# A change to a kernel

A Trainium2 kernel in raw Bass. Each change is traced through the code before it is run; then its result is given, and at the end why.

## The inputs

The reference program's inputs, by name, type and shape:

~~~text
x: float32 [64, 3, 96, 96]
cls_tok: float32 [1, 1, 192]
L0_tok_W: float32 [192, 768]
L0_tok_b: float32 [192]
L0_attn_W_Q: float32 [12, 192, 64]
L0_attn_b_Q: float32 [12, 64]
L0_attn_W_K: float32 [12, 192, 64]
L0_attn_b_K: float32 [12, 64]
L0_attn_W_V: float32 [12, 192, 64]
L0_attn_b_V: float32 [12, 64]
L0_attn_W_O: float32 [12, 64, 192]
L0_attn_b_O: float32 [192]
L0_ffn_gate_w: float32 [192, 8]
L0_ffn_gate_b: float32 [8]
L0_ffn_w1: float32 [8, 192, 768]
L0_ffn_b1: float32 [8, 768]
L0_ffn_w2: float32 [8, 768, 192]
L0_ffn_b2: float32 [8, 192]
~~~

## The kernel

This version passes the check below. Parts that the changes do not touch are left out, as marked.

~~~python
import concourse.bass as bass
from concourse import mybir
from contextlib import ExitStack
def vit_tower_kernel(nc, x, cls_tok, tok_w, tok_b, w_q, b_q, w_k, b_k, w_v, b_v, w_o, b_o,
                     gate_w, gate_b, w1, b1, w2, b2, out):
    fp32, bf16 = mybir.dt.float32, mybir.dt.bfloat16
    fp32r = mybir.dt.float32r
    i32, u32 = mybir.dt.int32, mybir.dt.uint32
    ALU = mybir.AluOpType
    ACT = mybir.ActivationFunctionType
    AX = mybir.AxisListType
    P = 128
    NI, C, IMG, _ = x.shape
    D, F_IN = tok_w.shape
    KER = 16
    STEP = IMG // KER
    T = STEP * STEP + 1
    H, _, DH = w_q.shape
    HD = H * DH
    E, _, F = w1.shape
    D1 = D - P
# ... lines 22 to 26 left out
    TT = G3 * T
    NT = -(-NI // G3)
    NIT = NT // 2
    NTOK = NI * T
    NPAD = NT * TT
    LAST = NTOK - (NT - 1) * TT
    HC = H // 2
    HB = 4
    NG = H // HB
    KH = F // P
    W2T = 2 * TT
    ROW = D + 2
    REGION = NTOK + P
# ... lines 40 to 44 left out
    assert NTILE % U == 0 and NT % 2 == 0 and ROWS_A * NI == P
# ... lines 46 to 50 left out
    queue = nc.dram_tensor("queue", [(E + 1) * REGION, ROW], fp32).ap()
    ctx = ExitStack()
    with ctx:
# ... lines 54 to 57 left out
        bank = [ctx.enter_context(nc.psum_tensor(f"bank{i}", [P, 512], fp32)) for i in range(8)]
        ident = sb("ident", [P, P])
# ... lines 60 to 65 left out
        idtab = sb("idtab", [P, NT])
# ... lines 67 to 72 left out
        assert 4 * NPAD <= 2 * E * F
        wo = sb("wo", [P, HC, D])
        gw0, gw1 = sb("gw0", [P, E]), sb("gw1", [D1 + 1, E])
# ... lines 76 to 83 left out
        w1bl = w1s[:, :].bitcast(fp32r)[0:D1 + 2, E * F:2 * E * F]
        assert XE + KF * D + 2 * D <= 2 * E * F
        WHI, WLO, WHH, WL1 = range(4)
        with nc.sbuf_tensor("wp", [P, 4, 3 * HD], fp32r) as wp:
            pass
        w2s = sb("w2s", [P, E, KH, D])
        assert 4 * 3 * HD <= E * KH * D
        b2s = sb("b2s", [P, E, D])
        slot0 = sb("slot0", [P, E])
        xq = [sb(f"xq{u}", [P, ROW]) for u in range(U)]
# ... lines 94 to 102 left out
        with ExitStack() as ca:
# ... lines 104 to 107 left out
            wraw0, wraw1 = sba("wraw0", [P, F_IN]), sba("wraw1", [D1, F_IN])
# ... lines 109 to 148 left out
            def _(sp):
# ... lines 150 to 165 left out
                for n, w in enumerate((w_q, w_k, w_v)):
# ... lines 167 to 169 left out
                    for r in range(2):
                        sp.dma_start(wraw[r * D1:(r + 1) * D1, 1, cols].rearrange("c (h e) -> c h e", h=H),
# ... lines 172 to 174 left out
                sp.dma_start(gw1[0:D1, :], gate_w[P:D, :]).then_inc(ld_small, 16)
                sp.dma_start(gw1[D1:D1 + 1, :], gate_b.rearrange("(a e) -> a e", a=1)).then_inc(ld_small, 16)
# ... lines 177 to 182 left out
                for g in range(GROUPS):
# ... lines 184 to 189 left out
                    if g == 1:
# ... lines 191 to 195 left out
                        sp.dma_start(wraw[D1:D1 + 2, 1, :], bqkv_split[:, :]).then_inc(bhl_in, 16)
# ... lines 197 to 203 left out
            def _(act):
# ... lines 205 to 207 left out
                for s in range(TILES_A + 3):
# ... lines 209 to 213 left out
                    if s == 2:
                        act.wait_ge(cls_full, 1)
                        act.wait_ge(const_pool, 5)
                        for part, rows, off in ((XHI, P, 0), (XH1, D1, P), (XHL, D1, P)):
                            last = nc.scalar.copy(xp[0:rows, part, 0:NTOK].rearrange("c (b t) -> c b t", t=T)[:, :, 0],
                                                  bank[7][0:rows, off:off + NI])
                        last.then_inc(xt_out, 1)
# ... lines 221 to 226 left out
                    if n >= 0:
                        g, pj = divmod(n, STEP)
                        act.wait_ge(lt_done, n + 1)
                        for part, rows, off in ((XHI, P, 0), (XH1, D1, P), (XHL, D1, P)):
                            last = nc.scalar.copy(columns(n, part, 0, rows),
                                                  bank[6 + n % 2][0:rows, off:off + P].rearrange("c (r b) -> c r b", r=ROWS_A))
                        last.then_inc(xt_out, 1)
                act.wait_ge(bhl_in, 16)
                nc.scalar.copy(wp[D1:D1 + 2, WL1, :], wraw[D1:D1 + 2, 1, :])
                act.wait_ge(w_acc0, 16)
            @block.gpsimd
            def _(pool):
                pool.memset(ident[:, :], 0.0).then_inc(pool_link, 1)
                pool.wait_ge(pool_link, 1)
                pool.affine_select(out=ident[:, :], in_=ident[:, :], compare_op=ALU.not_equal, fill=1.0,
# ... lines 242 to 245 left out
                pool.memset(xparts[0:D1, XH1, NTOK:NPAD], 0.0).then_inc(const_pool, 1)
                pool.wait_ge(const_pool, 4)
                pool.memset(xparts[D1:P, XH1, :], 1.0).then_inc(const_pool, 1)
# ... lines 249 to 284 left out
            def _(dve):
# ... lines 286 to 304 left out
                def low_tokens(n):
# ... lines 306 to 309 left out
                    nc.vector.tensor_tensor(columns(n, XHL, D1, P), src[0:D1, P:2 * P].rearrange("c (r b) -> c r b", r=ROWS_A),
                                            columns(n, XH1, 0, D1).bitcast(fp32), ALU.subtract).then_inc(xt_low, 1)
                for s in range(TILES_A + 4):
                    if s == 3:
# ... lines 314 to 316 left out
                        nc.vector.tensor_tensor(cls[D1:P, XHL, :], bank[7][0:D1, P:P + NI],
                                                cls[0:D1, XH1, :].bitcast(fp32), ALU.subtract).then_inc(xt_low, 1)
# ... lines 319 to 323 left out
                    if 0 <= m < 6:
                        dve.wait_ge(whi_done, m + 1)
                        cols = slice(m % 3 * HD, (m % 3 + 1) * HD)
                        rows = (P, D1)[m // 3]
                        nc.vector.tensor_tensor(wp[0:rows, (WLO, WL1)[m // 3], cols], wraw[0:rows, m // 3, cols],
                                                wp[0:rows, (WHI, WHH)[m // 3], cols].bitcast(fp32), ALU.subtract)
                    if s == 1:
# ... lines 331 to 337 left out
                        nc.vector.tensor_copy(identb[:, :], ident[0:TT, 0:TT])
                        nc.vector.tensor_copy(idtab[:, :], idtabi[:, :])
                        link(nc.vector.tensor_copy(iota8[:, :], iotai[:, :]))
                        nc.vector.tensor_scalar(slot0[:, :], iota8[:, :], float(REGION), None, ALU.mult).then_inc(const_dve, 1)
# ... lines 342 to 369 left out
            def _(pe):
                pe.wait_ge(const_pool, 1)
                pe.wait_ge(ld_tokw, 32)
                for k in range(KF):
                    nc.tensor.transpose(bank[k][:, 0:P], wraw0[:, k * P:(k + 1) * P], ident[:, :])
                    nc.tensor.transpose(bank[k][:, P:D], wraw1[:, k * P:(k + 1) * P], ident[0:D1, 0:D1]).then_inc(wt_full, 1)
                pe.wait_ge(wt_out, KF)
                for s in range(TILES_A + 3):
                    if s < TILES_A:
# ... lines 379 to 382 left out
                        for k in range(KF):
                            last = nc.tensor.transpose(bank[2 * (s % 2) + k // 4][:, (k % 4) * P:(k % 4 + 1) * P],
                                                       xc[s % 2][:, k * P:(k + 1) * P], ident[:, :])
                        last.then_inc(tr_done, 1)
                    if s == 2:
                        pe.wait_ge(cls_xn, 1)
                        nc.tensor.transpose(bank[7][:, 0:NI], clsn[:, 0:P], ident[0:NI, 0:NI])
                        nc.tensor.transpose(bank[7][0:D1, P:P + NI], clsn[:, P:D], ident[0:NI, 0:NI]).then_inc(cls_full, 1)
                    n = s - 1
                    if 0 <= n < TILES_A:
# ... lines 393 to 396 left out
                        for k in range(KF):
                            last = nc.tensor.matmul(bank[4 + n % 2][:, 0:D], pxt[n % 2][:, k, :], wtok[:, k, :],
                                                    start=(k == 0), stop=(k == KF - 1))
                        last.then_inc(emb_done, 1)
                    n = s - 3
                    if n >= 0:
# ... lines 403 to 405 left out
                        nc.tensor.transpose(bank[6 + n % 2][:, 0:P], xn[n % 2][:, 0:P], ident[:, :])
                        nc.tensor.transpose(bank[6 + n % 2][0:D1, P:2 * P], xn[n % 2][:, P:D], ident[:, :]).then_inc(lt_done, 1)
        PROJ_JOBS, ROT_JOBS, TAIL_JOBS = 5, 6, 6
        with ExitStack() as cb:
            def sbb(name, shape, dt=fp32):
                return cb.enter_context(nc.sbuf_tensor(name, shape, dt))
            def semb(name):
                return cb.enter_context(nc.semaphore(name))
# ... lines 414 to 420 left out
            zt = [sbb(f"zt{j}", [P, HC, TT]) for j in range(2)]
            hb = [sbb(f"hb{j}", [TT, D]) for j in range(2)]
            h2 = [sbb(f"h2{j}", [TT, D]) for j in range(2)]
            stb = [sbb(f"stb{j}", [TT, 6]) for j in range(2)]
# ... lines 425 to 431 stand in the diff
            mx8 = [sbb(f"mx8{j}", [TT, 8]) for j in range(2)]
            ix8 = [sbb(f"ix8{j}", [TT, 8], u32) for j in range(2)]
            ixf = [sbb(f"ixf{j}", [TT, 2]) for j in range(2)]
            msk = [sbb(f"msk{j}", [TT, 2, E]) for j in range(2)]
            mskb = [sbb(f"mskb{j}", [TT, E], bf16) for j in range(2)]
            dl = [sbb(f"dl{j}", [TT, 1]) for j in range(2)]
            el = [sbb(f"el{j}", [TT, 2]) for j in range(2)]
            s8 = [sbb(f"s8{j}", [TT, 3, E]) for j in range(2)]
            slf = [sbb(f"slf{j}", [TT, 2]) for j in range(2)]
            sli = [sbb(f"sli{j}", [TT, 2], u32) for j in range(2)]
            b1r = sbb("b1r", [P, E * F // P])
            b1hl = sbb("b1hl", [P, 2, E * F // P])
            padrow = sbb("padrow", [P, ROW])
            padid = sbb("padid", [P, 1], i32)
            cntf, cnti = sbb("cntf", [1, E]), sbb("cnti", [1, E], i32)
            tilef = sbb("tilef", [1, E])
            cum = [tilef] + [sbb(f"cum{n}", [1, E]) for n in range(1, 4)]
# ... lines 449 to 455 left out
            full = [semb(f"full{b}") for b in range(8)]
            free = [semb(f"free{b}") for b in range(8)]
            xs_ready, row1_done, p_done = semb("xs_ready"), semb("row1_done"), semb("p_done")
            even_done, scored, sub_done, exp_done = semb("even_done"), semb("scored"), semb("sub_done"), semb("exp_done")
            h2_done, mvb_done, rsb_done, xnb_done = semb("h2_done"), semb("mvb_done"), semb("rsb_done"), semb("xnb_done")
# ... lines 461 to 467 stand in the diff
            att_link, tail_link, pool_linkb = semb("att_link"), semb("tail_link"), semb("pool_link_b")
            ld_b1, b1_ready, b1_w, b1_in = semb("ld_b1"), semb("b1_ready"), semb("b1_w"), semb("b1_in")
# ... lines 470 to 475 stand in the diff
            def head_of(g, n):
                return 2 * n + g if g < 2 else 2 * HB + n
            def turn(i, jobs, k):
                return i * jobs + k
            block = cb.enter_context(nc.Block())
            @block.sync
            def _(sp):
                def load_hb(i, j, rows=TT):
                    sp.wait_ge(h2_done, i * 2 + (j + 1))
                    sp.dma_start(hb[j][0:rows, :], resid_rows[bass.ds(i * W2T + j * TT, rows), :]).then_inc(hb_in[j], 16)
                def store_h2(i, j, rows=TT):
                    sp.wait_ge(h2_done, i * 2 + (j + 3))
                    sp.dma_start(acc[bass.ds(i * W2T + j * TT, rows), :], h2[j][0:rows, :]).then_inc(acc_w[j], 16)
                for j in range(2):
                    sp.sem_inc(acc_w[j], 1)
# ... lines 491 to 494 left out
                sp.dma_start(w1b[0:D1, :, :], w1[:, P:D, :].rearrange("e c f -> c e f")).then_inc(ld_w1, 16)
                sp.dma_start(w1b[D1:P, :, :], w1[:, P:D, :].rearrange("e c f -> c e f")).then_inc(ld_w1, 16)
# ... lines 497 to 499 left out
                with sp.Fori(0, NIT - 2) as i:
# ... lines 501 to 503 left out
                store_h2(NIT - 2, 0)
                load_hb(NIT - 1, 0)
                store_h2(NIT - 2, 1)
                load_hb(NIT - 1, 1, LAST)
                sp.wait_ge(b1_w, 32)
                sp.wait_ge(hib_done, E)
                sp.dma_start(w1b[D1:D1 + 2, :, :].rearrange("a e f -> a (e f)"), b1_split[:, :]).then_inc(b1_in, 16)
                store_h2(NIT - 1, 0)
                store_h2(NIT - 1, 1, LAST)
                sp.wait_ge(pads, 1)
                sp.dma_start(queue[E * REGION:E * REGION + P, :], padrow[:, :]).then_inc(pad_w, 16)
                sp.wait_ge(tables, 1)
                for e in range(E // 2):
                    row = sp.value_load(padtab[0:1, e:e + 1], min_val=e * REGION, max_val=e * REGION + NTOK)
                    sp.dma_start(queue[bass.ds(row, P), :], padrow[:, :]).then_inc(pad_w, 16)
                sp.wait_ge(pad_w, 16 * (E // 2 + 1))
                sp.wait_ge(pad_w2, 16 * (E // 2))
                sp.wait_ge(tables, 2)
                for j in range(2):
                    sp.wait_ge(scat[j], 32 * NIT)
                row = sp.value_load(rowtab[0:1, 0:1], min_val=0, max_val=E * REGION)
                sp.dma_start(xq[0][:, :], queue[bass.ds(row, P), :]).then_inc(xq_in[0], 16)
                sp.wait_ge(b1_in, 16)
                for j in range(2):
                    sp.wait_ge(acc_w[j], 16 * NIT + 1)
            @block.gpsimd
            def _(pool):
                def copy_tokens(i):
                    nc.gpsimd.tensor_copy(xs[:, :, :], xp[:, :, bass.ds(i * W2T, W2T)]).then_inc(xs_ready, 1)
                def rstd(i, j):
                    pool.wait_ge(mvb_done, i * 2 + (j + 1))
                    settle(pool)
                    nc.gpsimd.tensor_scalar(veb[j][:, :], mvb[j][:, 1:2], EPS, None, ALU.add).then_inc(pool_linkb, 1)
                    pool.wait_ge(pool_linkb, i * 2 + (j + 1))
                    nc.gpsimd.tensor_tensor(rsb[j][:, :], veb[j][:, :], mhalf[0:TT, :], ALU.pow).then_inc(rsb_done, 1)
                def next_tokens(i):
# ... lines 540 to 604 stand in the diff
                    act.wait_ge(full[b], turn(i, jobs, k))
                    nc.scalar.copy(dst, src).then_inc(free[b], 1)
                def qk_out(i, n):
                    drain(i, n % 2, PROJ_JOBS, n // 2 + 1, qk[:, n, :, :].rearrange("p a t -> p (a t)"),
# ... lines 609 to 620 left out
                def x2_out(i, k, j):
                    act.wait_ge(full[7], turn(i, TAIL_JOBS, k))
                    nc.scalar.copy(x2t0[j][:, :], bank[7][:, 0:TT])
                    nc.scalar.copy(x2t1[j][0:D1, :], bank[7][0:D1, TT:2 * TT]).then_inc(free[7], 1)
                def gate_exp(i, j):
                    act.wait_ge(dl_done, i * 2 + (j + 1))
                    nc.scalar.activation(el[j][:, 0:1], dl[j][:, :], ACT.Exp).then_inc(el_done, 1)
# ... lines 628 to 631 left out
                def body(i, tail=True, fill=qk_out, then=lambda n: None):
                    if tail:
                        x2_out(i - 1, 1, 0)
                    probs(i, 0)
                    v_out(i, 0)
                    v_out(i, 1)
                    then(0)
                    pt_out(i, 5, 1, 0)
                    pt_out(i, 6, 1, 1)
                    fill(i + 1, 0)
                    pt_out(i, 5, 2, 2)
                    probs(i, 1)
                    zt_out(i, 6, 2, 0, 0, 4)
                    zt_out(i, 5, 3, 0, 4, 2)
                    if tail:
                        gate_exp(i - 1, 0)
                    fill(i + 1, 1)
                    fill(i + 1, 2)
                    if tail:
                        x2_out(i - 1, 3, 1)
                    fill(i + 1, 3)
                    fill(i + 1, 4)
                    pt_out(i, 6, 3, 0)
                    pt_out(i, 5, 4, 1)
                    if tail:
                        gate_exp(i - 1, 1)
                    fill(i + 1, 5)
                    pt_out(i, 6, 4, 2)
                    then(1)
                    zt_out(i, 6, 5, 1, 0, 4)
                    zt_out(i, 5, 6, 1, 4, 2)
                    then(2)
                for b in range(2):
                    act.sem_inc(free[b], 1)
                for n in range(HC):
                    qk_out(0, n)
                body(0, tail=False)
                with act.Fori(1, NIT - 1) as i:
                    body(i)
# ... lines 671 to 681 left out
                body(NIT - 1, fill=lambda i, n: high_b(n), then=then)
                x2_out(NIT - 1, 1, 0)
                high_a(5)
                high_a(6)
                x2_out(NIT - 1, 3, 1)
                gate_exp(NIT - 1, 0)
                high_a(7)
                gate_exp(NIT - 1, 1)
                act.wait_ge(pads, 1)
                act.wait_ge(tables, 1)
                for e in range(E // 2, E):
                    row = act.value_load(padtab[0:1, e:e + 1], min_val=e * REGION, max_val=e * REGION + NTOK)
                    act.dma_start(queue[bass.ds(row, P), :], padrow[:, :]).then_inc(pad_w2, 16)
                act.wait_ge(pad_w2, 16 * (E // 2))
            @block.vector
            def _(dve):
                ATT_LINKS, TAIL_LINKS = 6, 16
                count = {"att": 0, "tail": 0}
# ... lines 700 to 703 left out
                def link_tail(i, ins):
                    count["tail"] += 1
                    ins.then_inc(tail_link, 1)
                    dve.wait_ge(tail_link, i * TAIL_LINKS + count["tail"])
                def sub_max(i, j):
                    dve.wait_ge(scored, i * 2 + (j + 1))
                    for g in range(NG):
                        sv = bank[2 + g][0:TT, 0:HB * TT].rearrange("q (h k) -> q h k", h=HB)
                        last = nc.vector.reduce_max(mx[j][:, g * HB:(g + 1) * HB], sv, AX.X)
                    link_att(i, last)
                    for g in range(NG):
                        sv = bank[2 + g][0:TT, 0:HB * TT].rearrange("q (h k) -> q h k", h=HB)
                        mb = mx[j][:, g * HB:(g + 1) * HB].rearrange("q (h o) -> q h o", o=1).to_broadcast([TT, HB, TT])
                        last = nc.vector.tensor_tensor(pr[j][:, g * HB:(g + 1) * HB, :], sv, mb, ALU.subtract)
                    last.then_inc(sub_done, 1)
                def norm_probs(i, j):
                    dve.wait_ge(exp_done, i * 2 + (j + 1))
                    link_att(i, nc.vector.reduce_sum(rinv[j][:, :], pr[j][:, :, :], AX.X))
                    link_att(i, nc.vector.reciprocal(rinv[j][:, :], rinv[j][:, :]))
# ... lines 723 to 725 left out
                def o_out(i, b, k, j):
                    dve.wait_ge(full[b], turn(i, ROT_JOBS, k))
                    dve.wait_ge(hb_in[j], (i + 1) * 16)
                    dve.wait_ge(acc_w[j], i * 16 + 1)
                    nc.vector.tensor_tensor(h2[j][:, :], bank[b][0:TT, 0:D], hb[j][:, :], ALU.add).then_inc(free[b], 1)
                    dve.wait_ge(free[b], turn(i, ROT_JOBS, k + 1))
                    nc.vector.bn_stats(stb[j][:, :], h2[j][:, :]).then_inc(h2_done, 1)
# ... lines 733 to 743 stand in the diff
                    nc.vector.tensor_copy(lg[j][:, :], bank[7][0:TT, 0:E]).then_inc(free[7], 1)
                    dve.wait_ge(free[7], turn(i, TAIL_JOBS, k + 1))
                    settle(dve)
                    link_tail(i, nc.vector.max(mx8[j][:, :], lg[j][:, :]))
                    nc.vector.tensor_tensor(dl[j][:, :], mx8[j][:, 1:2], mx8[j][:, 0:1], ALU.subtract).then_inc(dl_done, 1)
                    link_tail(i, nc.vector.max_index(ix8[j][:, :], mx8[j][:, :], lg[j][:, :]))
                    link_tail(i, nc.vector.tensor_copy(ixf[j][:, :], ix8[j][:, 0:2]))
                    for n in range(2):
                        last = nc.vector.tensor_scalar(msk[j][:, n, :], iota8[0:TT, :], ixf[j][:, n:n + 1], None, ALU.is_equal)
                    link_tail(i, last)
                    nc.vector.tensor_tensor(mskb[j][:, :], msk[j][:, 0, :], msk[j][:, 1, :], ALU.add).then_inc(mask_done, 1)
                def slots(i, k, j):
                    dve.wait_ge(full[7], turn(i, TAIL_JOBS, k))
                    link_tail(i, nc.vector.tensor_tensor(s8[j][:, 0, :], bank[7][0:TT, 0:E], slot0[0:TT, :], ALU.add))
                    nc.vector.tensor_tensor(slot0[:, :], bank[7][:, E:2 * E], slot0[:, :], ALU.add).then_inc(free[7], 1)
                    for n in range(2):
                        last = nc.vector.tensor_tensor_reduce(out=s8[j][:, 1 + n, :], in0=msk[j][:, n, :], in1=s8[j][:, 0, :],
                                                              scale=1.0, scalar=0.0, op0=ALU.mult, op1=ALU.add,
                                                              accum_out=slf[j][:, n:n + 1])
# ... lines 763 to 773 stand in the diff
                    w = w1bl[0:D1, e * F:(e + 1) * F]
                    nc.vector.tensor_tensor(w, w1b[0:D1, e, :], w1bh[0:D1, e * F:(e + 1) * F].bitcast(fp32), ALU.subtract)
                def low_a(e):
                    dve.wait_ge(hia_done, e + 1)
                    w = w1al[:, e * F:(e + 1) * F]
                    nc.vector.tensor_tensor(w, w1a[:, e, :], w1ah[:, e * F:(e + 1) * F].bitcast(fp32), ALU.subtract)
                def low_parts(n0, n1):
                    for n in range(n0, n1):
                        if n < E:
# ... lines 783 to 792 stand in the diff
                    norm_probs(i, 0)
# ... lines 794 to 811 stand in the diff
                    assert count["att"] == ATT_LINKS
                def link(ins):
                    count["tables"] += 1
                    ins.then_inc(link_b, 1)
                    dve.wait_ge(link_b, count["tables"])
                def tables_out():
# ... lines 818 to 834 left out
                    link(nc.vector.scalar_tensor_tensor(rowf[:, :], et[:, :], float(REGION), rowf[:, :], ALU.mult, ALU.add))
# ... lines 836 to 838 left out
                for j in range(2):
                    nc.vector.memset(x2t1[j][D1:D1 + 1, :], 1.0).then_inc(row1_done, 1)
                count["tables"] = 0
                dve.sem_inc(sub_done, 1)
                dve.sem_inc(h2_done, 2)
                for b in (5, 6, 7):
                    dve.sem_inc(free[b], 1)
                dve.wait_ge(ld_b1, 16)
                link(nc.vector.tensor_copy(b1hl[:, 0, :].bitcast(fp32r), b1r[:, :]))
                nc.vector.tensor_tensor(b1hl[:, 1, :].bitcast(fp32r), b1r[:, :], b1hl[:, 0, :], ALU.subtract).then_inc(b1_ready, 1)
# ... lines 849 to 873 stand in the diff
            def _(pe):
                mm = nc.tensor.matmul
                def start(i, b, jobs, k):
                    pe.wait_ge(free[b], turn(i, jobs, k))
                def mm_parts(o, w, x, x_stationary):
                    steps = ((WHI, XHI, P), (WLO, XHI, P), (WHI, XLO, P), (WHH, XHL, P), (WL1, XH1, D1 + 2))
                    for n, (wn, xn_, rows) in enumerate(steps):
                        pair = (w(wn, rows), x(xn_, rows))
                        last = mm(o, *(pair[::-1] if x_stationary else pair), start=(n == 0), stop=(n == len(steps) - 1))
                    return last
                def qk_proj(i, c):
                    b, k = c % 2, c // 2 + 1
                    start(i, b, PROJ_JOBS, k)
                    for n in range(2):
                        o = bank[b][:, n * W2T:(n + 1) * W2T]
                        cols = slice(n * HD + c * P, n * HD + (c + 1) * P)
                        last = mm_parts(o, lambda part, rows: wp[0:rows, part, cols],
                                        lambda part, rows: xp[0:rows, part, bass.ds(i * W2T, W2T)], False)
                    last.then_inc(full[b], 1)
                def v_proj(i, j):
                    for b in range(2):
# ... lines 895 to 897 left out
                        mm_parts(o, lambda part, rows: wp[0:rows, part, cols],
                                 lambda part, rows: xs[0:rows, part, j * TT:(j + 1) * TT], True).then_inc(full[b], 1)
                def scores(i, j):
# ... lines 901 to 903 left out
                    def head(g, n):
                        h = head_of(g, n)
                        rows = slice(DH * (h % 2), DH * (h % 2 + 1))
                        q = qk[rows, h // 2, 0, j * TT:(j + 1) * TT]
                        k = qk[rows, h // 2, 1, j * TT:(j + 1) * TT]
# ... lines 909 to 917 left out
                    for n in range(HB):
                        last = head(1, n)
                    last.then_inc(scored, 1)
                def pt_job(i, b, k, j, g):
                    pe.wait_ge(p_done, i * 2 + (j + 1))
                    start(i, b, ROT_JOBS, k)
                    for n in range(HB):
                        last = nc.tensor.transpose(bank[b][0:TT, n * TT:(n + 1) * TT], pr[j][:, g * HB + n, :], ident[0:TT, 0:TT])
                    last.then_inc(full[b], 1)
                def pv_job(i, b, k, j, chunks, pt_turns):
# ... lines 928 to 930 left out
                    for m, c in enumerate(chunks):
                        for half in range(2):
                            h = 2 * c + half
                            g, n = (half, c) if h < 2 * HB else (2, h - 2 * HB)
                            last = mm(bank[b][DH * half:DH * (half + 1), m * TT:(m + 1) * TT], vs[j][:, h, :], pt[g][:, n, :],
                                      start=True, stop=True)
                    last.then_inc(full[b], 1)
                def o_job(i, b, k, j, zt_turns):
                    for zb, zk in zt_turns:
                        pe.wait_ge(free[zb], turn(i, ROT_JOBS, zk + 1))
                    start(i, b, ROT_JOBS, k)
# ... lines 942 to 952 stand in the diff
                    mm(bank[7][0:TT, 0:E], x2t1[j][:, :], gw1[:, :], start=False, stop=True).then_inc(full[7], 1)
                def rank_job(i, k, j, rows=TT):
                    pe.wait_ge(mask_done, i * 2 + (j + 1))
# ... lines 956 to 967 stand in the diff
                    if tail:
                        gate_job(i - 1, 2, 0)
                    scores(i, 1)
                    v_proj(i, 1)
                    pt_job(i, 5, 1, 0, 0)
                    pt_job(i, 6, 1, 0, 1)
                    if more:
# ... lines 975 to 977 left out
                    pe.wait_ge(free[1], turn(i, PROJ_JOBS, 5))
                    pv_job(i, 6, 2, 0, range(4), [(5, 1), (6, 1)])
                    pv_job(i, 5, 3, 0, range(4, HC), [(5, 2)])
                    if more:
# ... lines 982 to 988 stand in the diff
                        gate_job(i - 1, 4, 1)
                    if more:
                        qk_proj(i + 1, 4)
                    pt_job(i, 6, 3, 1, 0)
                    pt_job(i, 5, 4, 1, 1)
                    if tail:
                        rank_job(i - 1, 5, 0)
                    if more:
# ... lines 997 to 999 left out
                    if tail:
                        rank_job(i - 1, 6, 1)
                    pe.wait_ge(free[0], turn(i, PROJ_JOBS, 6))
                    pe.wait_ge(free[1], turn(i, PROJ_JOBS, 6))
                    pv_job(i, 6, 5, 1, range(4), [(6, 3), (5, 4)])
                    pv_job(i, 5, 6, 1, range(4, HC), [(6, 4)])
                pe.wait_ge(ld_small, 16 * 4)
# ... lines 1007 to 1021 stand in the diff
        with ExitStack() as cc:
            def sbc(name, shape, dt=fp32):
                return cc.enter_context(nc.sbuf_tensor(name, shape, dt))
            def semc(name):
                return cc.enter_context(nc.semaphore(name))
            idx = [sbc(f"idx{u}", [P, 1], u32) for u in range(U)]
# ... lines 1028 to 1030 left out
            xh1 = [sbc(f"xh1{u}", [D1 + 2, P], fp32r) for u in range(2)]
# ... lines 1032 to 1046 left out
            def _(sp):
                def load_rows(t, u):
                    row = sp.value_load(rowtab[0:1, bass.ds(t, 1)], min_val=0, max_val=E * REGION)
                    sp.dma_start(xq[u][:, :], queue[bass.ds(row, P), :]).then_inc(xq_in[u], 16)
                for u in range(1, U):
                    load_rows(u, u)
                with sp.Fori(0, NLOOP - 1) as i:
# ... lines 1054 to 1058 left out
            def _(pool):
                pool.sem_inc(added, U)
                with pool.Fori(0, NLOOP) as i:
                    for u in range(U):
                        pool.wait_ge(y_scaled, i * U + (u + 3))
                        pool.sem_inc(settled, 1)
                        nc.gpsimd.indirect_dma_start(
                            out=acc[:, :], out_offset=bass.IndirectOffsetOnAxis(idx[u][:, :], 0),
                            in_=yout[u][:, :], in_offset=None, bounds_check=NTOK + P - 1, oob_is_err=True,
                            compute_op=ALU.add).then_inc(sent[u], 16)
                        pool.wait_ge(sent[u], i * 16 + 16)
                        pool.sem_inc(added, 1)
            @block.scalar
            def _(act):
                def step(i, u):
                    t = i * U + u
                    act.wait_ge(h_full, t + 1)
                    for n in range(2):
                        last = nc.scalar.activation(hid[:, n * F // 2:(n + 1) * F // 2],
                                                    bank[1 + 2 * (u % 2) + n][:, 0:F // 2], ACT.Gelu)
                    last.then_inc(gelu_done, 1)
# ... lines 1080 to 1089 left out
                act.sem_inc(gelu_done, 1)
                act.sem_inc(y_scaled, 2)
                step(0, 0)
                def body(i, more=True):
                    for u in range(U):
                        rest(i, u)
                        if u < U - 1:
                            step(i, u + 1)
                        elif more:
                            step(i + 1, 0)
                        scale(i, u)
                with act.Fori(0, NLOOP - 1) as i:
                    body(i)
                body(NLOOP - 1, more=False)
            @block.vector
            def _(dve):
                LINKS = 2
                def rows_in(i, u):
# ... lines 1108 to 1111 left out
                    nc.vector.tensor_copy(xh1[v][0:D1, :], bank[0][0:D1, P:2 * P]).then_inc(link_c, 1)
                    nc.vector.tensor_copy(xhl[v][0:D1, :], bank[0][0:D1, P:2 * P]).then_inc(link_c, 1)
                    dve.wait_ge(link_c, t * LINKS + 2)
                    nc.vector.tensor_tensor(xl0[v][:, :], bank[0][:, 0:P], xh0[v][:, :].bitcast(fp32), ALU.subtract)
                    nc.vector.tensor_tensor(xhl[v][D1:P, :], bank[0][0:D1, P:2 * P], xh1[v][0:D1, :].bitcast(fp32),
# ... lines 1117 to 1124 left out
                def add_bias(i, u):
                    t = i * U + u
                    e = dve.value_load(exptab[0:1, bass.ds(t, 1)], min_val=0, max_val=E - 1)
                    dve.wait_ge(y_full, t + 1)
                    dve.wait_ge(y_scaled, t + 1)
                    nc.vector.tensor_tensor(ysum[u % 2][:, :], bank[7][:, 0:D],
                                            b2s[:, :, :].rearrange("p e d -> p (e d)")[:, bass.ds(e * D, D)],
                                            ALU.add).then_inc(y_added, 1)
                for v in range(2):
                    nc.vector.memset(xh1[v][D1:D1 + 2, :].bitcast(fp32), 1.0)
                dve.sem_inc(y_added, 1)
                dve.sem_inc(xt_ready, 1)
                rows_in(0, 0)
                rows_in(0, 1)
                def body(i, more=True):
                    for u in range(U):
                        rest(i, u)
                        if u < U - 2:
                            rows_in(i, u + 2)
                        elif more:
                            rows_in(i + 1, u + 2 - U)
                        add_bias(i, u)
                with dve.Fori(0, NLOOP - 1) as i:
                    body(i)
                body(NLOOP - 1, more=False)
            @block.tensor
            def _(pe):
                mm = nc.tensor.matmul
                w2_f = w2s[:, :, :, :].rearrange("p e k d -> p (e k d)")
                def transpose_rows(i, u):
# ... lines 1155 to 1157 left out
                    nc.tensor.transpose(bank[0][:, 0:P], xq[u][:, 0:P], ident[:, :])
                    nc.tensor.transpose(bank[0][0:D1, P:2 * P], xq[u][:, P:D], ident[:, :]).then_inc(xt_full, 1)
                def up(i, u, e):
# ... lines 1161 to 1163 left out
                    for n in range(2):
                        o = bank[1 + 2 * (u % 2) + n][:, 0:F // 2]
                        cols = bass.ds(e * F + n * F // 2, F // 2)
# ... lines 1167 to 1170 left out
                        last = mm(o, xh1[v][:, :], w1bl[:, cols], start=False, stop=True)
                    last.then_inc(h_full, 1)
                def transpose_hidden(i, u):
                    t = i * U + u
                    pe.wait_ge(gelu_done, t + 2)
                    for k in range(KH):
                        last = nc.tensor.transpose(bank[5 + k // 4][:, (k % 4) * P:(k % 4 + 1) * P],
                                                   hid[:, k * P:(k + 1) * P], ident[:, :])
                        if k in (3, KH - 1):
                            last.then_inc(ht_full, 1)
                def down(i, u, e):
# ... lines 1182 to 1185 left out
                    for k in range(KH):
                        last = mm(bank[7][:, 0:D], hidt[:, k, :], w2_f[:, bass.ds(e * (KH * D) + k * D, D)],
                                  start=(k == 0), stop=(k == KH - 1))
                    last.then_inc(y_full, 1)
                def expert(t):
                    return pe.value_load(exptab[0:1, bass.ds(t, 1)], min_val=0, max_val=E - 1)
                def body(i, more=True):
                    for u in range(U):
                        transpose_hidden(i, u)
                        if u < U - 2:
                            transpose_rows(i, u + 2)
                        elif more:
                            transpose_rows(i + 1, u + 2 - U)
                        if u < U - 1:
                            up(i, u + 1, expert(i * U + u + 1))
                        elif more:
                            up(i + 1, 0, expert((i + 1) * U))
                        down(i, u, expert(i * U + u))
# ... lines 1204 to 1207 left out
                with pe.Fori(0, NLOOP - 1) as i:
                    body(i)
                body(NLOOP - 1, more=False)
# ... lines 1211 to 1229 left out
~~~

## The check

Each version is built for the chip and then run in the instruction-level simulator with its race detector on. The run must end, and the outputs must be finite and agree with the reference within bounds. A version can fail by a data race, a semaphore race, a deadlock, NaN or inf, wrong values, a read of memory that it has not written, or a refusal by the build. The simulator fills memory that was never written with NaN and refuses most reads of bytes that still belong to an earlier tile.

## Change 1, to the kernel above

~~~diff
--- before.py
+++ after.py
@@ -425,7 +425,7 @@
             mvb = [sbb(f"mvb{j}", [TT, 2]) for j in range(2)]
             veb = [sbb(f"veb{j}", [TT, 1]) for j in range(2)]
             rsb = [sbb(f"rsb{j}", [TT, 1]) for j in range(2)]
-            xr = [[sbb(f"xr{j}{k}", [TT, ROW]) for k in range(2)] for j in range(2)]
+            xr = [[[sbb(f"xr{p}{j}{k}", [TT, ROW]) for k in range(2)] for j in range(2)] for p in range(2)]
             x2t0 = [sbb(f"x2t0{j}", [P, TT]) for j in range(2)]
             x2t1 = [sbb(f"x2t1{j}", [D1 + 1, TT]) for j in range(2)]
             lg = [sbb(f"lg{j}", [TT, E]) for j in range(2)]
@@ -461,7 +461,6 @@
             mask_done, dl_done, el_done = semb("mask_done"), semb("dl_done"), semb("el_done")
             slot_done, row_done = semb("slot_done"), semb("row_done")
             scat = [semb(f"scat{j}") for j in range(2)]
-            xr_free = [semb(f"xr_free{j}") for j in range(2)]
             settled = {e.engine: semb(f"settled{n}") for n, e in enumerate((nc.vector, nc.gpsimd))}
             hb_in = [semb(f"hb_in{j}") for j in range(2)]
             acc_w = [semb(f"acc_w{j}") for j in range(2)]
@@ -470,6 +469,8 @@
             iotas, pads, pad_w, link_b = semb("iotas"), semb("pads"), semb("pad_w"), semb("link_b")
             pad_w2 = semb("pad_w2")
             hia_done, hib_done = semb("hia_done"), semb("hib_done")
+            NPAIR = (NIT - 3) // 2
+            assert NIT % 2 == 1
             def settle(engine):
                 engine.sem_inc(settled[engine.engine], 1)
             POOL_LOW = 3
@@ -540,65 +541,60 @@
                     pool.wait_ge(full[1], turn(i, PROJ_JOBS, PROJ_JOBS))
                     settle(pool)
                     copy_tokens(i + 1)
-                def row_copies(i, j):
+                def row_copies(i, j, p):
                     pool.wait_ge(xnb_done, i * 2 + (j + 1))
                     settle(pool)
-                    nc.gpsimd.tensor_copy(xr[j][1][:, 0:D], xr[j][0][:, 0:D])
+                    nc.gpsimd.tensor_copy(xr[p][j][1][:, 0:D], xr[p][j][0][:, 0:D])
                     for k in range(2):
-                        last = nc.gpsimd.tensor_copy(xr[j][k][:, D + 1:D + 2], idtab[0:TT, bass.ds(i * 2 + j, 1)])
+                        last = nc.gpsimd.tensor_copy(xr[p][j][k][:, D + 1:D + 2], idtab[0:TT, bass.ds(i * 2 + j, 1)])
                     last.then_inc(row_done, 1)
-                def send_rows(i, j, rows=TT):
+                def send_rows(i, j, p, rows=TT):
                     pool.wait_ge(row_done, i * 2 + (j + 1))
                     pool.wait_ge(slot_done, i * 2 + (j + 1))
                     settle(pool)
                     for k in range(2):
                         nc.gpsimd.indirect_dma_start(
                             out=queue[:, :], out_offset=bass.IndirectOffsetOnAxis(sli[j][0:rows, k:k + 1], 0),
-                            in_=xr[j][k][0:rows, :], in_offset=None,
+                            in_=xr[p][j][k][0:rows, :], in_offset=None,
                             bounds_check=(E + 1) * REGION - 1, oob_is_err=True).then_inc(scat[j], 16)
                 def low_a(e):
                     pool.wait_ge(hia_done, e + 1)
                     w = w1al[:, e * F:(e + 1) * F]
                     nc.gpsimd.tensor_tensor(w, w1a[:, e, :], w1ah[:, e * F:(e + 1) * F].bitcast(fp32), ALU.subtract)
-                def rows_left(i, j):
-                    pool.wait_ge(scat[j], i * 32 + 32)
-                    pool.sem_inc(xr_free[j], 1)
-                def body(i, tail=True, more=True):
-                    if tail:
-                        row_copies(i - 1, 0)
+                def body(i, p, tail=True, more=True):
+                    if tail:
+                        row_copies(i - 1, 0, 1 - p)
                         rstd(i - 1, 1)
                     if more:
                         next_tokens(i)
                     if tail:
-                        row_copies(i - 1, 1)
-                        send_rows(i - 1, 0)
+                        row_copies(i - 1, 1, 1 - p)
+                        send_rows(i - 1, 0, 1 - p)
                     rstd(i, 0)
                     if tail:
-                        rows_left(i - 1, 0)
-                        send_rows(i - 1, 1)
-                        rows_left(i - 1, 1)
+                        send_rows(i - 1, 1, 1 - p)
                 copy_tokens(0)
-                for j in range(2):
-                    pool.sem_inc(xr_free[j], 1)
                 pool.iota(tii[:, :], pattern=[[1, NTILE]], base=0, channel_multiplier=0).then_inc(iotas, 1)
                 pool.memset(padrow[:, :], 0.0).then_inc(iotas, 1)
                 pool.iota(padid[:, :], pattern=[[0, 1]], base=NTOK, channel_multiplier=1).then_inc(iotas, 1)
                 pool.wait_ge(iotas, 3)
                 pool.tensor_copy(padrow[:, D + 1:D + 2], padid[:, :]).then_inc(pads, 1)
-                body(0, tail=False)
-                with pool.Fori(1, NIT - 1) as i:
-                    body(i)
-                body(NIT - 1, more=False)
-                row_copies(NIT - 1, 0)
+                body(0, 0, tail=False)
+                with pool.Fori(0, NPAIR) as n:
+                    body(n * 2 + 1, 1)
+                    body(n * 2 + 2, 0)
+                body(NIT - 2, (NIT - 2) % 2)
+                body(NIT - 1, (NIT - 1) % 2, more=False)
+                row_copies(NIT - 1, 0, (NIT - 1) % 2)
                 low_a(0)
                 rstd(NIT - 1, 1)
-                row_copies(NIT - 1, 1)
+                row_copies(NIT - 1, 1, (NIT - 1) % 2)
                 for e in range(1, POOL_LOW):
                     low_a(e)
-                send_rows(NIT - 1, 0)
-                send_rows(NIT - 1, 1, LAST)
+                send_rows(NIT - 1, 0, (NIT - 1) % 2)
+                send_rows(NIT - 1, 1, (NIT - 1) % 2, LAST)
                 for j in range(2):
-                    rows_left(NIT - 1, j)
+                    pool.wait_ge(scat[j], 32 * NIT)
             @block.scalar
             def _(act):
                 def drain(i, b, jobs, k, dst, src):
@@ -733,11 +729,12 @@
                     dve.wait_ge(h2_done, i * 2 + (j + 3))
                     settle(dve)
                     nc.vector.bn_aggr(mvb[j][:, :], stb[j][:, :]).then_inc(mvb_done, 1)
-                def norm(i, j):
+                def norm(i, j, p, reused=True):
                     dve.wait_ge(rsb_done, i * 2 + (j + 1))
                     dve.wait_ge(mvb_done, i * 2 + (j + 1))
-                    dve.wait_ge(xr_free[j], i + 1)
-                    nc.vector.tensor_scalar(xr[j][0][:, 0:D], h2[j][:, :], mvb[j][:, 0:1], rsb[j][:, 0:1],
+                    if reused:
+                        dve.wait_ge(scat[j], i * 32 - 32)
+                    nc.vector.tensor_scalar(xr[p][j][0][:, 0:D], h2[j][:, :], mvb[j][:, 0:1], rsb[j][:, 0:1],
                                             ALU.subtract, ALU.mult).then_inc(xnb_done, 1)
                 def route(i, k, j):
                     dve.wait_ge(full[7], turn(i, TAIL_JOBS, k))
@@ -763,11 +760,11 @@
                     link_tail(i, last)
                     dve.wait_ge(free[7], turn(i, TAIL_JOBS, k + 1))
                     nc.vector.tensor_copy(sli[j][:, :], slf[j][:, :])
-                def weights(i, j):
+                def weights(i, j, p):
                     dve.wait_ge(el_done, i * 2 + (j + 1))
                     link_tail(i, nc.vector.tensor_scalar(el[j][:, 1:2], el[j][:, 0:1], 1.0, None, ALU.add))
-                    link_tail(i, nc.vector.reciprocal(xr[j][0][:, D:D + 1], el[j][:, 1:2]))
-                    nc.vector.tensor_tensor(xr[j][1][:, D:D + 1], el[j][:, 0:1], xr[j][0][:, D:D + 1],
+                    link_tail(i, nc.vector.reciprocal(xr[p][j][0][:, D:D + 1], el[j][:, 1:2]))
+                    nc.vector.tensor_tensor(xr[p][j][1][:, D:D + 1], el[j][:, 0:1], xr[p][j][0][:, D:D + 1],
                                             ALU.mult).then_inc(slot_done, 1)
                 def low_b(e):
                     dve.wait_ge(hib_done, e + 1)
@@ -783,10 +780,10 @@
                             low_b(n)
                         else:
                             low_a(n - E + POOL_LOW)
-                def body(i, tail=True, low=None):
+                def body(i, p, tail=True, low=None, reused=True):
                     count["att"] = count["tail"] = 0
                     if tail:
-                        norm(i - 1, 0)
+                        norm(i - 1, 0, 1 - p, reused)
                     sub_max(i, 0)
                     if tail:
                         o_out(i - 1, 6, 6, 1)
@@ -794,18 +791,18 @@
                     sub_max(i, 1)
                     if tail:
                         route(i - 1, 2, 0)
-                        norm(i - 1, 1)
+                        norm(i - 1, 1, 1 - p, reused)
                     norm_probs(i, 1)
                     if tail:
                         route(i - 1, 4, 1)
                         slots(i - 1, 5, 0)
-                        weights(i - 1, 0)
+                        weights(i - 1, 0, 1 - p)
                     if low:
                         low(0, 2)
                     o_out(i, 5, 5, 0)
                     if tail:
                         slots(i - 1, 6, 1)
-                        weights(i - 1, 1)
+                        weights(i - 1, 1, 1 - p)
                         assert count["tail"] == TAIL_LINKS
                     if low:
                         low(2, 5)
@@ -849,25 +846,29 @@
                 dve.wait_ge(iotas, 1)
                 nc.vector.tensor_copy(tif[:, :], tii[:, :])
                 nc.vector.tensor_scalar(first[:, :], iota8[0:1, :], -float(REGION), float(P - 1), ALU.mult, ALU.add)
-                body(0, tail=False)
-                with dve.Fori(1, NIT - 1) as i:
-                    body(i)
-                body(NIT - 1, low=low_parts)
+                body(0, 0, tail=False)
+                body(1, 1, reused=False)
+                body(2, 0)
+                with dve.Fori(1, NPAIR) as n:
+                    body(n * 2 + 1, 1)
+                    body(n * 2 + 2, 0)
+                body(NIT - 2, (NIT - 2) % 2)
+                body(NIT - 1, (NIT - 1) % 2, low=low_parts)
                 last_tail = NIT - 1
                 count["tail"] = 0
-                norm(last_tail, 0)
+                norm(last_tail, 0, last_tail % 2)
                 low_parts(5, 9)
                 o_out(last_tail, 6, 6, 1)
                 route(last_tail, 2, 0)
                 low_parts(9, 10)
-                norm(last_tail, 1)
+                norm(last_tail, 1, last_tail % 2)
                 low_parts(10, 11)
                 route(last_tail, 4, 1)
                 slots(last_tail, 5, 0)
-                weights(last_tail, 0)
+                weights(last_tail, 0, last_tail % 2)
                 slots(last_tail, 6, 1)
                 nc.vector.tensor_copy(padtab[:, :], slot0[0:1, :]).then_inc(tables, 1)
-                weights(last_tail, 1)
+                weights(last_tail, 1, last_tail % 2)
                 tables_out()
                 low_parts(11, 13)
             @block.tensor
@@ -942,11 +943,11 @@
                     for c in range(HC):
                         last = mm(bank[b][0:TT, 0:D], zt[j][:, c, :], wo[:, c, :], start=(c == 0), stop=(c == HC - 1))
                     last.then_inc(full[b], 1)
-                def x2_job(i, k, j):
+                def x2_job(i, k, j, p):
                     pe.wait_ge(xnb_done, i * 2 + (j + 1))
                     start(i, 7, TAIL_JOBS, k)
-                    nc.tensor.transpose(bank[7][:, 0:TT], xr[j][0][:, 0:P], ident[0:TT, 0:TT])
-                    nc.tensor.transpose(bank[7][0:D1, TT:2 * TT], xr[j][0][:, P:D], ident[0:TT, 0:TT]).then_inc(full[7], 1)
+                    nc.tensor.transpose(bank[7][:, 0:TT], xr[p][j][0][:, 0:P], ident[0:TT, 0:TT])
+                    nc.tensor.transpose(bank[7][0:D1, TT:2 * TT], xr[p][j][0][:, P:D], ident[0:TT, 0:TT]).then_inc(full[7], 1)
                 def gate_job(i, k, j):
                     start(i, 7, TAIL_JOBS, k)
                     mm(bank[7][0:TT, 0:E], x2t0[j][:, :], gw0[:, :], start=True, stop=False)
@@ -956,12 +957,12 @@
                     start(i, 7, TAIL_JOBS, k)
                     mm(bank[7][0:TT, 0:E], tri[0:rows, :], mskb[j][0:rows, :], start=True, stop=True)
                     mm(bank[7][:, E:2 * E], onesb[0:rows, :], mskb[j][0:rows, :], start=True, stop=True).then_inc(full[7], 1)
-                def body(i, tail=True, more=True):
+                def body(i, p, tail=True, more=True):
                     pe.wait_ge(free[0], turn(i, PROJ_JOBS, 4))
                     pe.wait_ge(free[1], turn(i, PROJ_JOBS, 4))
                     scores(i, 0)
                     if tail:
-                        x2_job(i - 1, 1, 0)
+                        x2_job(i - 1, 1, 0, 1 - p)
                         o_job(i - 1, 6, 6, 1, [(6, 5), (5, 6)])
                     pe.wait_ge(xs_ready, i + 1)
                     v_proj(i, 0)
@@ -982,7 +983,7 @@
                         qk_proj(i + 1, 1)
                         qk_proj(i + 1, 2)
                     if tail:
-                        x2_job(i - 1, 3, 1)
+                        x2_job(i - 1, 3, 1, 1 - p)
                     if more:
                         qk_proj(i + 1, 3)
                     if tail:
@@ -1007,15 +1008,17 @@
                 for c in range(HC):
                     qk_proj(0, c)
                 pe.wait_ge(row1_done, 2)
-                body(0, tail=False)
-                with pe.Fori(1, NIT - 1) as i:
-                    body(i)
-                body(NIT - 1, more=False)
+                body(0, 0, tail=False)
+                with pe.Fori(0, NPAIR) as n:
+                    body(n * 2 + 1, 1)
+                    body(n * 2 + 2, 0)
+                body(NIT - 2, (NIT - 2) % 2)
+                body(NIT - 1, (NIT - 1) % 2, more=False)
                 last_tail = NIT - 1
                 o_job(last_tail, 6, 6, 1, [(6, 5), (5, 6)])
-                x2_job(last_tail, 1, 0)
+                x2_job(last_tail, 1, 0, last_tail % 2)
                 gate_job(last_tail, 2, 0)
-                x2_job(last_tail, 3, 1)
+                x2_job(last_tail, 3, 1, last_tail % 2)
                 gate_job(last_tail, 4, 1)
                 rank_job(last_tail, 5, 0)
                 rank_job(last_tail, 6, 1, LAST)
~~~

### Trace

1. Hunks in order.
- Hunk 1: `xr` gains an outer index, `xr[p][j][k]`. Four SBUF tensors `[TT, ROW]` become eight.
- Hunk 2: the semaphores `xr_free[j]` go.
- Hunk 3: `NPAIR = (NIT - 3) // 2` and `assert NIT % 2 == 1` arrive.
- Hunk 4, Pool: `row_copies` and `send_rows` take `p`. `rows_left` and its waits on `scat[j]` go, the loop handles pairs, and one final wait `scat[j] >= 32 * NIT` is added.
- Hunk 5, DVE: `norm` waits on `scat[j] >= i*32 - 32` in place of `xr_free[j] >= i + 1`, or on nothing when `reused=False`.
- Hunk 6: `weights` takes `p`. `slots`, which writes `sli[j]`, stays unchanged.
- Hunks 7 to 9: the DVE body passes `1 - p`. Tiles 0, 1 and 2 are peeled, then pairs, then two more.
- Hunks 10 to 13, PE: `x2_job` reads `xr[p][j][0]`, and its loop is paired.

2. Do the loops cover every tile with the right parity? Pool and PE run tile 0, then n = 0..NPAIR-1 giving tiles 1..2*NPAIR = NIT-3, then NIT-2 and NIT-1. DVE runs 0, 1, 2, then n = 1..NPAIR-1 giving 3..NIT-3, then the same two. With NIT = 11 as a trial value, NPAIR = 4: tiles 1..8, then 9 (p=1) and 10 (p=0). The asserted odd NIT makes the parity of NIT-2 equal 1. The ACT loop stays `act.Fori(1, NIT - 1)` and touches no `xr`. Coverage closes.

3. Do writers and readers name the same buffer? In body(i, p) the tail is i-1 with 1-p. Tile 1: `norm(0, 0, 0)`, `x2_job(0, 1, 0, 0)`, `row_copies(0, 0, 0)`, `send_rows(0, 0, 0)` and `weights(0, 0, 0)` all use `xr[0]`. Tile 2 uses `xr[1]` everywhere, and the last tail uses `last_tail % 2` everywhere.
Columns 0:D of k=0 come from `norm`, those of k=1 from `row_copies`. Column D comes from `weights`, and D+1 from `row_copies`. All are written before `send_rows` by `row_done` and `slot_done`. No unwritten byte is read.

4. Are the counts of the new wait right? Tail i reuses the buffer of tail i-2. Sends 0..i-2 give (i-1)*32, and the wait is `i * 32 - 32`. Tail 0 skips it, tail 1 waits for 0, tail 2 for 32, and tail 10 for 288. The arithmetic is right, provided that reaching the value means those particular sends have landed.

5. Does it? Formerly `rows_left(i - 1, 0)` stood on Pool after the send, so the next `send_rows` for that j was issued with nothing outstanding on `scat[j]`. Now Pool never waits on `scat` until the end.
Trace j=0. Pool body(1) issues send(0,0), two DMAs. Pool body(2) issues send(1,0) after `row_done` and `slot_done` for tile 1. `slot_done` follows `norm(1, 0)`, whose wait is `scat[0] >= 0`, always true. Four DMAs can therefore be in flight on `scat[0]`.
`norm(2, 0)` needs `rsb_done` of tile 2, from `rstd(2, 0)`, which Pool issues after `send_rows(1, 0, 1)`. So when DVE waits for 32, send(1,0) has already been issued, and its 32 increments may mix with those of send(0,0).
The Trainium skill's DMA page warns that two DMAs in flight sharing one semaphore let a threshold pass before the earlier has fully landed, and that issue order is not completion order. So `scat[0] >= 32` does not prove send(0,0) done, and `norm(2, 0)` overwrites `xr[0][0][0]`, which send(0,0) may still be reading. The same holds at every later tail and for j=1.

6. Which other buffers did `xr_free` protect? The DMA also takes its offsets from `sli[j]`, which has one copy per j. `slots(i, k, j)` writes it by `nc.vector.tensor_copy(sli[j][:, :], slf[j][:, :])`.
Before the change, `norm(i, j)` waited for `xr_free[j] >= i + 1`. Pool gave that only after `scat[j] >= 32*i`, so sends 0..i-1 had landed before slots(i) ran.
Now take i = 1, j = 0. DVE body(2) runs `norm(1, 0, 1)` with a wait for 0, then `route`, then `slots(1, 5, 0)`. Its printed waits are `full[7]`, `free[7]` and `tail_link`, besides the earlier `xnb`/`rsb` chain. None follows from completion of send(0,0).
Could Pool order cover it? `rsb_done` of tile 1 comes from `rstd(1, 0)`, placed after `send_rows(0, 0, 0)` in Pool's stream. That orders the issue, not the completion. For j=1, `rstd(1, 1)` in Pool body(2) likewise follows only the issue of send(0,1).
The Trainium skill says GpSimd cores build the descriptors, but not that the offset table is finished with once the next Pool instruction runs. Consecutive Pool instructions are no barrier between cores either. The offset read of send(0,0) and the DVE write for tile 1 stay unordered, with no semaphore between them.

7. Is `xr[1 - p]` itself safe from neighbours? PE reads `xr[p][j][0]` in `x2_job`. At tail 2 `xr[0]` is rewritten after tail 0's transposes, since `route(0, 2, 0)` waited on `full[7]`, which came from a gate job after `x2_out(0)`, which waited for that transpose. Pool's copies for tail 0 precede `rstd(1, 0)` on the queue, and `row_done` was awaited before send(0). This part closes.

8. Can anything deadlock? DVE waits only on sends already issued by Pool: `norm(2, 0)` needs send(0), whose requirements are `slot_done` 1 and `row_done` 1, both from DVE body(1) and Pool body(1). The final `pool.wait_ge(scat[j], 32 * NIT)` equals the total of all increments, and is unambiguous. No hang.

9. Space grows by 4*ROW*4 bytes per partition. The total cannot be formed from the printed lines, and operands keep their engines and memories.

10. Ranking. The `sli[j]` overwrite comes first: tail 1 writes it while send 0 has no completion edge to DVE, and no scat threshold above zero stands between them. The ambiguous `scat[j] >= 32` follows at tail 2. It could be reported as a semaphore race, and it also leaves `xr` unprotected. Both arise from removing `rows_left`. The forecast is a data race on the offset table, with a semaphore race on `scat` as the close alternative.

Verdict before the run: it fails with a data race (chance of passing: 8 in 100).

### Result

The version failed with a data race.

~~~text
RaceCondition: Single-core race (core 0)
WRITE(sli0) without proper synchronization with prior op READ(sli0) that updates scat0 to 16, but this WRITE only waited on scat0 >= 0.
Prior Instruction I-1428 :  PL DMACopy out=[dt.float32@queue_set:[[194, 22464], [1, 194]]] in=[dt.float32@xr000_set:[[194, 111], [1, 194]], dt.uint32@sli0_set:[[2, 111], [1, 1]], R[Pool_val_22463_1426]] queue=qPoolDynamic mode=Copy oob_is_err=True cce_op=AluOpType.bypass single_packet=False ant_dge_precooked=False  update:S[scat0]+=16
Current Instruction I-2187 : DVE TensorCopy wait:S[free7]>=12 out=[dt.uint32@sli0_set:[[2, 111], [1, 2]]] in=[dt.float32@slf0_set:[[2, 111], [1, 2]]] 
~~~

## Trying a fix

Step 6 found it. I-2187 is `slots(1, 5, 0)` (`free7>=12` is 1*6+5+1); I-1428 is `send_rows(0, 0, 0)`, k=0, taking `scat0` to 16. The single `sli[j]` needs sends 0..i-1 landed: `32*i`. Placed in `slots`, that wait also cures step 5.

~~~diff
--- before.py
+++ after.py
@@ -760,4 +760,5 @@
                     link_tail(i, last)
                     dve.wait_ge(free[7], turn(i, TAIL_JOBS, k + 1))
+                    dve.wait_ge(scat[j], i * 32)
                     nc.vector.tensor_copy(sli[j][:, :], slf[j][:, :])
                 def weights(i, j, p):
~~~

Send i follows `slot_done` of tail i, hence the new wait, so `i * 32` counts exactly sends 0..i-1. The `i * 32 - 32` in `norm` also becomes sound: send i-1 follows the increments it counts. Send i-1 needs nothing from `slots(i, k, j)`, so no cycle appears. `norm(i)` may still run beside send i-1. The remaining risks are the zero wait in `norm` at tail 1 and a second fault hidden in unprinted lines. Chance of passing: 87 in 100.

The patched version passed the check.

The run confirms the forecast; it was not run on a chip. The wait cures the fault. It gives up the overlap of send i-1 with the table write of tail i and the DVE work queued behind it; `norm(i)` may still overlap that send. The `scat[j]` wait in `norm` is now redundant, since `slots(i-1)` has waited for the same count. No run isolates the shared-count fault of step 5.

## Why change 1 failed

The rule that decides the case is the message's own: the read of the offset table ends with the DMA's increment, and a writer must be ordered after that count, by its own wait or through another engine's. Before the change, `rows_left` and `xr_free` held `norm(i, j)` until the scatters of tiles 0 to i-1 were complete, so `slots(i)` could safely rewrite `sli[j]`.

Step 5 has its own rule. An increment that a wait did not count is safe when it is ordered after the wait, or after the increments that the wait counted. In the failing version send 1 is ordered after neither at tail 2.

Harm on a chip from the named pair is unclear (not run). DVE's `rsb_done` wait reaches a Pool instruction issued after the DMA, and that instruction completes only when all eight cores have. Whether the offsets have always been read by then was not tested.

The trace in hindsight. The verdict before the run was right, and step 6 decided it with the reported pair. Step 6 notes that `rsb_done` gives issue order only. For the checker the message confirms this. For the chip the step does not weigh that the `rstd` completion needs all eight cores, so its conclusion that the read and the write stay unordered is not shown there. The second fault, in step 5, was not reported by any run. The patched version does not have it: the wait in `slots(i-1)` puts send i-1 after the increments that `norm(i)` counts.

To carry over. When a data buffer is doubled and its reuse wait is relaxed by one turn, check that everything else the old wait protected, here the offset table of the same DMA, is doubled too or stays ordered after the full count. Where the two turns in flight share a completion semaphore, check that the later turn's increments are ordered after the wait or after the increments that it counts.
